# A change to a kernel

A Trainium2 kernel in raw Bass. Each change is traced through the code before it is run; then its result is given, and at the end why.

## The inputs

The reference program's inputs, by name, type and shape:

~~~text
x: float32 [4, 1024, 1024]
ctx_1024: float32 [4, 1024, 512]
L0_xattn_Wq: float32 [128, 512]
L0_xattn_bq: float32 [128]
L0_xattn_Wk: float32 [128, 512]
L0_xattn_bk: float32 [128]
L0_ffn_gate_w: float32 [32, 1024]
L0_ffn_gate_b: float32 [32]
L0_ffn_w_gate: float32 [32, 1024, 512]
L0_ffn_b_gate: float32 [32, 512]
L0_ffn_w_up: float32 [32, 1024, 512]
L0_ffn_b_up: float32 [32, 512]
L0_ffn_w_down: float32 [32, 512, 1024]
L0_ffn_b_down: float32 [32, 1024]
~~~

## The kernel

This version passes the check below. Parts that the changes do not touch are left out, as marked.

~~~python
from contextlib import ExitStack
import concourse.bass as bass
from concourse import mybir
ALU = mybir.AluOpType
ACT = mybir.ActivationFunctionType
AX_X = mybir.AxisListType.X
F32 = mybir.dt.float32
F16 = mybir.dt.float16
I32 = mybir.dt.int32
U32 = mybir.dt.uint32
P = 128
EPS = 1e-5
# ... lines 13 to 15 left out
LO, HI = 0, 1
PASSES = ((HI, HI), (HI, LO), (LO, HI))
# ... lines 18 to 27 left out
    def inc(self, instruction, by=1):
# ... lines 29 to 35 left out
def guarded(eng, cond, body):
    if cond is None or cond is True:
        body()
    elif cond is not False:
# ... lines 40 to 45 left out
def xattn_moe_kernel(nc, x, ctx_in, Wq, bq, Wk, bk, gate_w, gate_b, w_gate, b_gate, w_up, b_up,
                     w_down, b_down, acc):
    B, L, H = x.shape
    C = ctx_in.shape[2]
    D = Wq.shape[0]
    E, _, I = w_gate.shape
# ... lines 52 to 65 left out
    with ExitStack() as whole:
# ... lines 67 to 71 left out
        stage = whole.enter_context(nc.sbuf_tensor("stage", [P, RING, CHUNK], F32))
# ... lines 73 to 76 left out
        xg = whole.enter_context(nc.sbuf_tensor("xg", [P, 2 * H], F16))
# ... lines 78 to 87 left out
        def cut_hi(act, e, par, c):
            act.wait_ge(s_stage[c % RING], 32 * e + 16 * (c // RING) + 16)
            act.activation(W[:, par, HI, c * CHUNK:(c + 1) * CHUNK], stage[:, c % RING, :], ACT.Copy, scale=S_W).then_inc(s_whi, 1)
        def cut_lo(dve, e, par, c):
            dve.wait_ge(s_whi, NCHUNK * e + c + 1)
            dve.scalar_tensor_tensor(out=W[:, par, LO, c * CHUNK:(c + 1) * CHUNK], in0=stage[:, c % RING, :], scalar=S_W,
                                     in1=W[:, par, HI, c * CHUNK:(c + 1) * CHUNK], op0=ALU.mult, op1=ALU.subtract).then_inc(s_wlo, 1)
        attention_and_routing(nc, locals())
        experts(nc, locals())
def attention_and_routing(nc, g):
    B, L, H, C, D, E, T = g["B"], g["L"], g["H"], g["C"], g["D"], g["E"], g["T"]
# ... lines 99 to 102 left out
    W, stage, NCHUNK, s_wlo = g["W"], g["stage"], g["NCHUNK"], g["s_wlo"]
    with ExitStack() as ctx:
# ... lines 105 to 112 left out
        xnh = [sb("xnh", [P, 2, H], F16)[:, :, :], g["xg"][:, :].rearrange("p (a h) -> p a h", a=2)]
# ... lines 114 to 117 left out
        before = sb("before", [P, P], F32)
# ... lines 119 to 168 left out
        xs = stage[:, 2, L:]
        padding = ah[:, :, :, :].rearrange("p a b c -> p (a b c)").bitcast(I32).rearrange("p (r c) -> p r c", c=4)
        wqk_in = xs[:, :].rearrange("p (w c) -> p w c", w=2)
# ... lines 172 to 209 left out
        s_xs = sem("ln1_ready")
        s_xhi = sem("ln1_hi")
        s_xlo = sem("ln1_lo")
# ... lines 213 to 240 left out
        QK_FIRST = 3
        S_LN = (S_ROWS, 1.0)
        LN1_FIRST = range(2)
        LN1_ALONE = {0: 2, 1: 3, 2: 4, 3: 5, 5: 6, 7: 7}
        def batch(bk):
            return bk[0] + bk[1]
        def following(bk):
            return bk[0], bk[1] + 1
        def per(n, bk, offset):
            return bk[0] * n + (bk[1] * n + offset)
        def tile(bk, offset):
            return per(NT, bk, offset)
        def landed(bk, n):
            return per(8 * NT, bk, 16 * n)
        def first(bk):
            return isinstance(bk[0], int) and batch(bk) == 0
        def lagged(bk, s, lag):
            if bk is None:
                return None
            if s >= lag:
                return (bk, s - lag) if s - lag < NT else None
            return None if first(bk) else ((bk[0], bk[1] - 1), NT + s - lag)
        def quarter(bk, n):
            return early[batch(bk)][n] if bk in ((0, 0), (0, 1)) else (psE_halves + psM_halves)[n]
        def quarter_order(bk):
            return QK_ORDER[batch(bk)] if bk in ((0, 0), (0, 1)) else range(4)
        def energy_of(bk, m):
            return psM if first(bk) and m % 2 else psE
        def par(bk):
            b = batch(bk)
            return slice(b % 2, b % 2 + 1) if isinstance(b, int) else at(nc, b % 2, 1)
        def schedule(eng, step, prepare):
            prepare()
            for s in range(NT):
                step(s, (0, 0), None, None)
            for s in range(2):
                step(s, (0, 1), (0, 0), None)
            for b in range(B - 1):
                more = b < B - 2
                for s in range(2, NT):
                    step(s, (b, 1), (b, 0), more)
                for s in range(2):
                    step(s, (b, 2), (b, 1), more)
            for s in range(2, NT + 2):
                step(s, None, (B - 1, 0), None)
        def beside_product(s, b1, b2, more):
            return b1 is not None and b2 is not None and lagged(b2, s, 1) is not None and (s >= 2 or more is not False)
        def product_alone(s, b1, more):
            return b1 is None or s < 2 and more is False
        def product_of(s, b1, more):
            return psE if product_alone(s, b1, more) and s % 2 else psM
        @block.sync
        def _(sp):
            for t in range(2):
                sp.sem_inc(s_xnout[t], 16)
            def load_x(dst, sems, b, t):
                sp.dma_start(dst[:, t % 2, :], x_rows[at(nc, b, B - 1), t].rearrange("o p h -> (o p) h")).then_inc(sems[t % 2], 16)
            def load_ctx(b):
                sp.dma_start(cx[:], ctx_in[at(nc, b, B - 1)].rearrange("o (t p) c -> p (o t) c", p=P)).then_inc(s_ctx, 16)
            def load_first_ctx(pair):
                rows = ctx_in[0, pair * 2 * P:(pair + 1) * 2 * P, :]
                sp.dma_start(cx[:, 2 * pair:2 * pair + 2, :], rows.rearrange("(t p) c -> p t c", p=P)).then_inc(s_ctx0[pair], 16)
            sp.dma_start(wqk_in[:, 0, :], g["Wq"]).then_inc(s_wqk, 16)
            sp.dma_start(wqk_in[:, 1, :], g["Wk"]).then_inc(s_wqk, 16)
            for pair in range(NT // 2):
                load_first_ctx(pair)
            sp.dma_start(gate_in, g["gate_w"]).then_inc(s_small, 16)
            sp.dma_start(bqk[:, 0:1], g["bq"].rearrange("(d o) -> d o", o=1)).then_inc(s_small, 16)
            sp.dma_start(bqk[:, 1:2], g["bk"].rearrange("(d o) -> d o", o=1)).then_inc(s_small, 16)
            sp.dma_start(gb[:], g["gate_b"].rearrange("(o e) -> o e", o=1).to_broadcast([P, E])).then_inc(s_small, 16)
            for t in range(2):
                load_x(x1, s_x1, 0, t)
            sp.wait_ge(s_padfill, 2)
            half = SLOTS // P // 2
            for part in range(2):
                sp.dma_start(slots[0:SLOTS, :].rearrange("(p r) c -> p r c", p=P)[:, part * half:(part + 1) * half, :],
                             padding).then_inc(s_padout, 16)
            sp.dma_start(slots[SLOTS:SLOTS + 2 * P, :].rearrange("(o r) c -> o r c", o=1),
                         padding[0:1, 0:2 * P, :]).then_inc(s_padout, 16)
            zero = x2T[:, :, :].rearrange("p k q -> p (k q)")
            sp.dma_start(xn_rows[T // P], zero.bitcast(F16)).then_inc(s_padout, 16)
            sp.dma_start(acc_rows[T // P], zero).then_inc(s_padout, 16)
# ... lines 323 to 338 stand in the diff
                if b1 is None and s == 2:
                    for done in (s_xs, s_alo, s_xlo, s_E):
                        sp.wait_ge(done, B * NT)
                    for c in range(RING):
                        g["load_chunk"](sp, 0, c)
                def next_x1():
                    alone(sp, s_xs, tile(b1, s + 1), s_past)
                    if s < NT - 2:
                        load_x(x1, s_x1, batch(b1), s + 2)
                    else:
                        load_x(x1, s_x1, batch(following(b1)), s + 2 - NT)
                def next_ctx():
                    alone(sp, s_cT, per(NT // 2, b1, NT), s_past)
                    load_ctx(batch(b1) + 2)
                def transposes():
                    sp.wait_ge(s_alo, tile(b1, s + 1))
# ... lines 355 to 360 stand in the diff
                    transpose_x(s)
                if b1 is not None:
                    if s == 1 and b2 is not None and batch(b1) == 1:
# ... lines 364 to 370 stand in the diff
                    if s == NT - 2 and not first(b1):
                        guarded(sp, b1[0] < B - 3, next_ctx)
                if b2 is not None and s < NT:
                    n = tile(b2, s)
                    sp.wait_ge(s_x2, tile(b2, s + 1))
                    sp.dma_start(acc_rows[bass.ds(n, 1)].rearrange("o p h -> (o p) h"), xr[:, s % 2, :]).then_inc(s_x2out[s % 2], 16)
                    sp.wait_ge(s_lo2, tile(b2, s + 1))
                    sp.dma_start(xn_rows[bass.ds(n, 1)].rearrange("o p h -> (o p) h"),
                                 x2h[:, s % 2].rearrange("p h a -> p (h a)")).then_inc(s_xnout[s % 2], 16)
                    if s < NT - 2 or b1 is not None:
                        alone(sp, s_x2out[s % 2], per(8 * NT, b2, 16 * (s // 2 + 1)), s_past)
                        load_x(xr, s_xr, batch(b2 if s < NT - 2 else following(b2)), (s + 2) % NT)
                    if b1 is None and s < NT - 1:
                        sp.wait_ge(s_wlo, s - 1)
                        g["load_chunk"](sp, 0, s - 2 + RING)
            schedule(sp, step, prepare)
            for t in range(2):
                sp.wait_ge(s_xnout[t], 16 * (B * NT // 2 + 1))
            for t in range(2):
                sp.wait_ge(s_slotout[t], 16 * TOPK * (B * NT // 2))
            sp.dma_start(g["idxg"][:], slots[0:P, :]).then_inc(g["s_idxg"], 16)
            sp.wait_ge(s_wlo, NT - 2)
            g["load_chunk"](sp, 0, NT - 3 + RING)
            for t in range(2):
                sp.wait_ge(s_x2out[t], 16 * B * NT // 2)
        @block.gpsimd
        def _(pool):
            pool.memset(ident[:], 0.0).then_inc(s_const, 1)
            pool.memset(ones[:], 1.0).then_inc(s_const, 1)
            pool.memset(before[:], 1.0).then_inc(s_const, 1)
            pool.memset(upto[:], 1.0).then_inc(s_const, 1)
            pool.memset(seen[:], 0.0).then_inc(s_const, 1)
            pool.wait_ge(s_const, 5)
            pool.affine_select(out=ident[:], in_=ident[:], compare_op=ALU.not_equal, fill=1.0, base=0,
                               pattern=[[-1, P]], channel_multiplier=1).then_inc(s_const, 1)
            pool.affine_select(out=before[:], in_=before[:], compare_op=ALU.is_gt, fill=0.0, base=0,
                               pattern=[[1, P]], channel_multiplier=-1).then_inc(s_const, 1)
            pool.affine_select(out=upto[:], in_=upto[:], compare_op=ALU.is_ge, fill=0.0, base=0,
                               pattern=[[1, E]], channel_multiplier=-1).then_inc(s_const, 1)
            pool.iota(iota_i[:], pattern=[[1, E]], base=0, channel_multiplier=0).then_inc(s_const, 1)
            pool.iota(iota_ti[:], pattern=[[1, MAXT]], base=0, channel_multiplier=0).then_inc(s_const, 1)
            pool.iota(tok_i[:], pattern=[[0, 1]], base=0, channel_multiplier=1).then_inc(s_const, 1)
            pool.memset(padding, 0).then_inc(s_const, 1)
            pool.memset(x2T[:], 0.0).then_inc(s_padfill, 1)
            pool.memset(neg_half[:], -0.5).then_inc(s_const, 1)
            pool.memset(pack[:], 0).then_inc(s_const, 1)
            pool.wait_ge(s_const, 14)
            pool.iota(padding[:, :, 0].rearrange("p (a l) -> p a l", l=P), pattern=[[0, padding.shape[1] // P], [1, P]],
                      base=T, channel_multiplier=0).then_inc(s_padfill, 1)
            def inverse_root(which, nth):
# ... lines 421 to 438 stand in the diff
                if done:
                    bt, n = done
                    alone(pool, s_pack, tile(bt, n + 1), s_past)
                    for k in range(TOPK):
                        pool.indirect_dma_start(
                            out=slots[:, :], out_offset=bass.IndirectOffsetOnAxis(dest[:, n % 2, k:k + 1], 0),
                            in_=pack[:, n % 2, k, :], in_offset=None).then_inc(s_slotout[n % 2], 16)
                if b2 is not None and s < NT:
                    inverse_root(1, tile(b2, s + 1))
            schedule(pool, step, prepare)
            pool.wait_ge(g["s_idxg"], 16)
            pool.indirect_dma_start(out=g["xg"][:], out_offset=None, in_=xn_tab[:, :],
                                    in_offset=bass.IndirectOffsetOnAxis(g["idxg"][:, 0:1].bitcast(U32), 0)).then_inc(g["s_xg"], 16)
        @block.scalar
        def _(act):
            act.wait_ge(s_wT, 1)
            act.activation(WT[:, :, :, :].rearrange("p w c d -> p (w c d)"), psT[:], ACT.Copy).then_inc(s_wTev, 1)
            def context(bk, pair):
                act.wait_ge(s_cT, per(NT // 2, bk, pair + 1))
                ps = first_pairs[pair] if first(bk) else psT
                act.activation(cxT[:, :, pair * 2 * P:(pair + 1) * 2 * P].rearrange("p c (t q) -> p t c q", t=2),
                               ps[:, :].rearrange("p (t c q) -> p t c q", t=2, c=KC), ACT.Copy).then_inc(s_cTev, 1)
            def ln1_hi(bk, t):
                if t >= 2 or not first(bk):
                    act.wait_ge(s_xT[t % 2], landed(bk, t // 2))
                act.wait_ge(s_xs, tile(bk, t + 1))
                act.activation(xnh[t % 2][:, HI, :], xs[:], ACT.Copy).then_inc(s_xhi, 1)
            def prepare():
                for pair in range(NT // 2):
                    context((0, 0), pair)
                ln1_hi((0, 0), 0)
                act.wait_ge(s_wT, 2)
                act.activation(gateT[:, :, :].rearrange("p k e -> p (k e)"), psE[:, 0:KH * E], ACT.Copy).then_inc(s_wTev, 1)
                ln1_hi((0, 0), 1)
                act.wait_ge(s_padout, 16 * 5)
            def step(s, b1, b2, more):
                own = more if s < 2 else None
                late = lagged(b2, s, 1)
                def exponent():
                    act.wait_ge(s_nmx, tile(b1, s + 1))
                    act.wait_ge(s_alo, tile(b1, s))
                    act.activation(prob[:], energy_of(b1, s)[:], ACT.Exp, bias=nmx[:, 0:1], accum_out=psm[:, 0:1]).then_inc(s_exp, 1)
                def hi_parts():
                    if s >= 2 or not first(b1):
                        act.wait_ge(s_AT[s % 2], landed(b1, s // 2))
                    act.wait_ge(s_sc, tile(b1, s + 1))
                    act.activation(ah[:, s % 2, HI, :], prob[:], ACT.Copy, scale=sc[:, 0:1]).then_inc(s_ahi, 1)
                    if b2 is not None:
                        ln1_hi(b1, s)
                    elif s in LN1_ALONE:
                        ln1_hi(b1, LN1_ALONE[s])
                if beside_product(s, b1, b2, more):
                    bt, n = late
                    exponent()
                    act.wait_ge(s_xnout[n % 2], per(8 * NT, bt, 16 * (n // 2 + 1)))
                    act.wait_ge(s_xs2, tile(bt, n + 1))
                    act.activation(x2h[:, n % 2, :, HI], xs2[:], ACT.Copy, scale=S_ROWS).then_inc(s_hi2, 1)
                    act.wait_ge(s_x2T, tile(bt, n + 1))
                    act.activation(x2T[:], psT[:, :].rearrange("p (k q) -> p k q", q=P), ACT.Copy).then_inc(s_x2Tev, 1)
                    hi_parts()
                    if s in CTX_STEPS:
                        guarded(act, more, lambda: context(following(b1), s - CTX_STEPS[0]))
                    act.wait_ge(s_nv0, tile(bt, n + 1))
                    act.activation(ex[:, n % 2, :], v8[:, n % 2, 0:TOPK], ACT.Exp, bias=nv0[:, n % 2:n % 2 + 1],
                                   accum_out=es[:, n % 2:n % 2 + 1]).then_inc(s_ex, 1)
                    return
                if b1 is not None:
                    guarded(act, own, exponent)
                    if b2 is None and s - 1 in CTX_ALONE:
                        context(following(b1), s - 1)
                if late:
                    bt, n = late
                    act.wait_ge(s_xnout[n % 2], per(8 * NT, bt, 16 * (n // 2 + 1)))
                    act.wait_ge(s_xs2, tile(bt, n + 1))
                    act.activation(x2h[:, n % 2, :, HI], xs2[:], ACT.Copy, scale=S_ROWS).then_inc(s_hi2, 1)
                if b1 is not None:
                    guarded(act, own, hi_parts)
                if late:
                    act.wait_ge(s_x2T, tile(bt, n + 1))
                    act.activation(x2T[:], psT[:, :].rearrange("p (k q) -> p k q", q=P), ACT.Copy).then_inc(s_x2Tev, 1)
# ... lines 519 to 534 left out
        def _(pe):
# ... lines 536 to 558 left out
            def context(bk, pair):
                if first(bk):
                    pe.wait_ge(s_ctx0[pair], 16)
                elif pair == 0:
# ... lines 563 to 574 left out
            def queries_and_keys(bk):
                pe.wait_ge(s_cTev, per(NT // 2, bk, NT // 2))
                for n in range(4):
                    if n == 0 and not first(bk):
                        pe.wait_ge(s_exp, NT * batch(bk))
                    if n == 2 and not first(bk):
                        pe.wait_ge(s_x2, NT * (batch(bk) - 1))
                    one_quarter(bk, n)
# ... lines 583 to 585 left out
            def prepare():
# ... lines 587 to 591 left out
                for done, n in enumerate(QK_ORDER[0][:QK_FIRST]):
# ... lines 593 to 599 left out
                pe.wait_ge(s_qkev, QK_FIRST)
# ... lines 601 to 616 left out
            def both(s, b1, b2, more):
# ... lines 618 to 644 left out
                if s == NT - 1:
                    def next_batch():
                        queries_and_keys(following(b1))
# ... lines 648 to 655 left out
            def step(s, b1, b2, more):
# ... lines 657 to 661 left out
                def next_energies():
                    if s < NT - 1:
                        if b2 is not None:
                            pe.wait_ge(s_exp, tile(b1, s + 1))
                        elif s > 0:
# ... lines 667 to 672 left out
                if b2 is not None and s < NT:
# ... lines 674 to 676 left out
                    elif s > 0 or not first(b2):
# ... lines 678 to 681 left out
                if late:
                    bt, n = late
                    pe.wait_ge(s_xs2, tile(bt, n + 1))
                    transpose_words(xs2, s_x2T)
                def logits_beside(m):
                    if m == 4:
                        pe.wait_ge(s_x2Tev, tile(bt, n + 1))
                        if n >= 1 or not first(bt):
                            pe.wait_ge(s_lgev, tile(bt, n))
                    if 4 <= m < 4 + KH:
                        logits_block(m - 4)
                if b2 is not None and s < NT:
                    product(product_of(s, b1, more), b2, s, 1, range(KH // 2), logits_beside if late else None)
                elif late:
                    for m in range(4, 4 + KH):
                        logits_beside(m)
                if b1 is not None and b2 is None:
                    if s == 0:
                        one_quarter(b1, QK_ORDER[0][QK_FIRST])
                    if s in CTX_ALONE:
                        if s > 0:
                            pe.wait_ge(s_cTev, per(NT // 2, following(b1), s))
                        context(following(b1), s)
                    if s in QK_ALONE:
                        n = QK_ORDER[1][s - QK_ALONE[0]]
                        pe.wait_ge(s_cTev, per(NT // 2, following(b1), NT // 2))
                        one_quarter(following(b1), n)
                if b2 is not None and s < NT:
                    product(product_of(s, b1, more), b2, s, 1, range(KH // 2, KH)).then_inc(s_xm, 1)
                if b1 is not None:
                    if b2 is not None:
                        guarded(pe, own, next_energies)
                    if s == NT - 1:
                        pe.wait_ge(s_exp, tile(b1, NT))
                        first_energies(following(b1))
                if late:
                    rank(bt, n)
            schedule(pe, step, prepare)
            pe.wait_ge(s_seen, B * NT + 1)
            pe.matmul(psQ[0:E, 0:1], seen[:], ones[:, 0:1], start=True, stop=True).then_inc(s_tail, 1)
            pe.wait_ge(s_tailv, 1)
            pe.matmul(psR[0:E, 0:1], upto[:], ncol[:, 0:1], start=True, stop=True).then_inc(s_tail, 1)
            pe.wait_ge(s_tailv, 2)
            pe.matmul(psE[0:1, HALF:HALF + E], ncol[:, 0:1], upto[:], start=True, stop=False)
            pe.matmul(psE[0:1, HALF:HALF + E], few[:, 0:1], ident[0:E, 0:E], start=False, stop=True)
            pe.matmul(psE[0:1, 0:E], ncol[:, 0:1], upto[:], start=True, stop=True).then_inc(s_tail, 1)
            pe.matmul(psM[0:1, 0:MAXT], ones[0:E, 0:1], ge[:], start=True, stop=True).then_inc(s_tail, 1)
        @block.vector
        def _(dve):
            def link(tally, ins):
                tally.inc(ins)
                dve.wait_ge(tally.sem, tally.now())
            def every_k(row):
                return row[:, :].rearrange("p (o e) -> p o e", o=1).to_broadcast([P, TOPK, E])
            def statistics(which, src, n):
                v = Tally(s_ln[which], n * 3)
                for h in range(2):
                    v.inc(dve.bn_stats(st[:, h, :], src[:, h * HALF:(h + 1) * HALF]))
                alone(dve, v.sem, v.now(), s_past)
                link(v, dve.bn_aggr(mv[:, which, :], st[:, :, :]))
                dve.tensor_scalar(ve[:, which:which + 1], mv[:, which, 1:2], EPS, S_LN[which] ** -2, ALU.add, ALU.mult).then_inc(s_var[which], 1)
            def normalise(which, out, src, ready, n):
                dve.wait_ge(s_rstd[which], n + 1)
                dve.tensor_scalar(out, src, mv[:, which, 0:1], rstd[:, which:which + 1],
                                  ALU.subtract, ALU.mult).then_inc(ready, 1)
            def second_norm(bt, n):
                if n >= 1 or batch(bt) > 0:
                    alone(dve, s_x2T, tile(bt, n), s_past)
                normalise(1, xs2[:], xr[:, n % 2, :], s_xs2, tile(bt, n))
            first = Tally(s_once)
            dve.wait_ge(s_const, 11)
            link(first, dve.tensor_copy(iota_e[:], iota_i[:]))
            link(first, dve.tensor_scalar(ebase[:], iota_e[:], float(T), None, ALU.mult))
            link(first, dve.tensor_copy(iota_t[:], iota_ti[:]))
            link(first, dve.tensor_copy(tok[:], tok_i[:]))
            dve.memset(lg[:], 0.0).then_inc(s_ready, 1)
            dve.memset(psm[:], 0.0).then_inc(s_seen, 1)
            dve.wait_ge(s_small, 16 * 4)
            dve.wait_ge(s_wTev, 1)
            def lone_statistics(t):
                dve.wait_ge(s_x1[t % 2], 16 * (t // 2 + 1))
                statistics(0, x1[:, t % 2, :], t)
            def lone_normalise(t):
# ... lines 765 to 775 stand in the diff
                    dve.wait_ge(s_qk, per(4, bk, done + 1))
                    dve.tensor_scalar(qk[:, n // 2, n % 2 * HALF:(n % 2 + 1) * HALF], quarter(bk, n),
                                      bqk[:, n // 2:n // 2 + 1], None, ALU.add).then_inc(s_qkev, 1)
            def step(s, b1, b2, more):
                own = more if s < 2 else None
                late, latest = lagged(b2, s, 1), lagged(b2, s, 2)
                def maximum_and_norm():
                    v = Tally(s_soft, tile(b1, s) * 2)
                    dve.wait_ge(s_E, tile(b1, s + 1))
                    link(v, dve.reduce_max(mx[:, 0:1], energy_of(b1, s)[:], axis=AX_X))
                    dve.tensor_scalar(nmx[:, 0:1], mx[:, 0:1], -1.0, None, ALU.mult).then_inc(s_nmx, 1)
                    if b2 is None and s > 0:
                        lo_parts(s - 1)
                    if b2 is None and s == NT - 1:
                        queries_and_keys(following(b1))
                    if b2 is not None and s > 0:
                        second_norm(*late)
                    if b2 is not None:
                        dve.wait_ge(s_x1[s % 2], per(8 * NT, b1, 16 * (s // 2 + 1)))
                        statistics(0, x1[:, s % 2, :], tile(b1, s))
                    elif s in LN1_ALONE:
                        lone_statistics(LN1_ALONE[s])
                    dve.wait_ge(s_exp, tile(b1, s + 1))
                    link(v, dve.reciprocal(sc[:, 1:2], psm[:, 0:1]))
                    dve.tensor_scalar(sc[:, 0:1], sc[:, 1:2], S_PROB, None, ALU.mult).then_inc(s_sc, 1)
                    assert v.n == 2
                    if b2 is None:
                        if s in LN1_ALONE:
                            lone_normalise(LN1_ALONE[s])
                        if s == 0:
                            queries_and_keys(b1, range(QK_FIRST, 4))
                        return
                    if s == 0 and batch(b1) == 1:
                        dve.wait_ge(s_xlo, tile(b1, 0))
                    normalise(0, xs[:], x1[:, s % 2, :], s_xs, tile(b1, s))
                def lo_parts(s=s):
                    dve.wait_ge(s_ahi, tile(b1, s + 1))
# ... lines 813 to 823 stand in the diff
                    bt, n = late
                    dve.wait_ge(s_hi2, tile(bt, n + 1))
                    dve.scalar_tensor_tensor(out=x2h[:, n % 2, :, LO], in0=xs2[:], scalar=S_ROWS, in1=x2h[:, n % 2, :, HI],
                                             op0=ALU.mult, op1=ALU.subtract).then_inc(s_lo2, 1)
                if latest:
                    bt, n = latest
                    j = n % 2
                    v = Tally(s_slot, tile(bt, n) * 8)
                    dve.wait_ge(s_rank, tile(bt, n + 1))
                    link(v, dve.tensor_tensor(rk[:], psQ[:, 0:E], ebase[:], ALU.add))
                    link(v, dve.tensor_tensor(junk[:, :, :], oh[:, j], every_k(rk), ALU.mult))
                    v.inc(dve.tensor_reduce(dest_f[:], junk[:, :, :], AX_X, ALU.add))
                    alone(dve, v.sem, v.now(), s_past)
                    if n >= 2 or batch(bt) > 0:
                        dve.wait_ge(s_slotout[j], per(8 * NT * TOPK, bt, 16 * TOPK * (n // 2)))
                    v.inc(dve.tensor_copy(dest[:, j, :], dest_f[:]))
                    dve.wait_ge(s_ex, tile(bt, n + 1))
                    link(v, dve.reciprocal(er[:], es[:, j:j + 1]))
                    v.inc(dve.tensor_scalar(pack[:, j, :, 1].bitcast(F32), ex[:, j, :], er[:], None, ALU.mult))
                    v.inc(dve.tensor_scalar(pack[:, j, :, 2].bitcast(F32), ex[:, j, :], er[:], 1.0 / (S_ACT * S_W),
                                            ALU.mult, ALU.mult))
                    v.inc(dve.tensor_copy(pack[:, j, :, 0], tok[:].to_broadcast([P, TOPK])))
                    dve.wait_ge(v.sem, v.now())
                    dve.tensor_tensor(seen[:], seen[:], mask[:, j, :], ALU.add).then_inc(s_seen, 1)
                    dve.tensor_scalar(tok[:], tok[:], float(P), None, ALU.add).then_inc(s_pack, 1)
                    alone(dve, s_pack, tile(bt, n + 1), s_past)
                    assert v.n == 7 + 1
                if b1 is not None and (b2 is not None or s == NT - 1):
                    guarded(dve, own, lo_parts)
                if late:
                    bt, n = late
                    j = n % 2
                    v = Tally(s_top, tile(bt, n) * 4)
                    dve.wait_ge(s_lgt, tile(bt, n + 1))
                    dve.tensor_tensor(lg[:], psR[:, 0:E], gb[:], ALU.add).then_inc(s_lgev, 1)
                    alone(dve, s_lgev, tile(bt, n + 1), s_past)
                    link(v, dve.max(v8[:, j, :], lg[:]))
                    dve.tensor_scalar(nv0[:, j:j + 1], v8[:, j, 0:1], -1.0, None, ALU.mult).then_inc(s_nv0, 1)
                    link(v, dve.max_index(i8[:], v8[:, j, :], lg[:]))
                    link(v, dve.tensor_copy(i4[:], i8[:, 0:TOPK]))
                    link(v, dve.tensor_tensor(oh[:, j], every_k(iota_e),
                                              i4[:, :].rearrange("p (k o) -> p k o", o=1).to_broadcast([P, TOPK, E]), ALU.is_equal))
                    dve.tensor_reduce(mask[:, j, :], oh[:, j].rearrange("p k e -> p e k"), AX_X, ALU.add).then_inc(s_mask, 1)
                    assert v.n == 4
                if b2 is not None and s < NT:
                    dve.wait_ge(s_xr[s % 2], per(8 * NT, b2, 16 * (s // 2 + 1)))
                    dve.wait_ge(s_xm, tile(b2, s + 1))
                    dve.scalar_tensor_tensor(out=xr[:, s % 2, :], in0=product_of(s, b1, more)[:], scalar=1.0 / (S_ROWS * S_PROB),
                                             in1=xr[:, s % 2, :], op0=ALU.mult, op1=ALU.add).then_inc(s_x2, 1)
                    alone(dve, s_x2, tile(b2, s + 1), s_past)
                    statistics(1, xr[:, s % 2, :], tile(b2, s))
                    if b1 is None or s == NT - 1 or own is False:
                        second_norm(b2, s)
                    if b1 is None and s >= 3:
                        g["cut_lo"](dve, 0, 0, s - 3)
                if b1 is not None and b2 is not None and s == NT - 1:
                    guarded(dve, more, lambda: queries_and_keys(following(b1)))
            schedule(dve, step, prepare)
            z = Tally(s_once, first.n)
            dve.wait_ge(s_tail, 1)
            link(z, dve.tensor_copy(ncol[:, 3:4], psQ[0:E, 0:1]))
            link(z, dve.tensor_scalar(ge[:, 0:T // P], iota_t[:, 0:T // P], float(P), ncol[:, 3:4], ALU.mult, ALU.is_lt))
            link(z, dve.reduce_sum(ncol[:, 2:3], ge[:, 0:T // P], axis=AX_X))
            link(z, dve.scalar_tensor_tensor(out=few[:, 0:1], in0=ncol[:, 2:3], scalar=float(P), in1=ncol[:, 3:4],
                                             op0=ALU.mult, op1=ALU.subtract))
            link(z, dve.tensor_scalar(few[:, 0:1], few[:, 0:1], float(P // 2), -1.0, ALU.is_ge, ALU.mult))
            link(z, dve.tensor_scalar(few[:, 1:2], ncol[:, 2:3], float(MIN_TILES), None, ALU.is_gt))
            link(z, dve.tensor_tensor(few[:, 0:1], few[:, 0:1], few[:, 1:2], ALU.mult))
            dve.tensor_scalar(ncol[:, 0:1], ncol[:, 2:3], float(MIN_TILES), None, ALU.max).then_inc(s_tailv, 1)
            dve.wait_ge(s_tailv, 1)
            link(z, dve.tensor_scalar(ncol[:, 1:2], ncol[:, 0:1], -float(P), float(T), ALU.mult, ALU.add))
            dve.wait_ge(s_tail, 2)
            link(z, dve.tensor_copy(ncol[:, 2:3], psR[0:E, 0:1]))
            link(z, dve.tensor_scalar(ge[:], iota_t[:], ncol[:, 2:3], ncol[:, 1:2], ALU.is_ge, ALU.mult))
            dve.memset(tile_start[:], 0).then_inc(s_tailv, 1)
            dve.wait_ge(s_tailv, 2)
            dve.wait_ge(s_tail, 3)
            link(z, dve.tensor_scalar(tile_start[0:1, E + 1:E + 2], psE[0:1, E - 1:E], -1.0, None, ALU.add))
            link(z, dve.tensor_copy(full_end[0:1, 0:E], psE[0:1, HALF:HALF + E]))
            dve.tensor_copy(tile_start[0:1, 1:E + 1], psE[0:1, 0:E]).then_inc(s_tailv, 1)
            dve.wait_ge(s_tail, 4)
            link(z, dve.scalar_tensor_tensor(out=rowf[:], in0=iota_t[0:1, :], scalar=float(P), in1=psM[0:1, 0:MAXT],
                                             op0=ALU.mult, op1=ALU.add))
# ... lines 907 to 910 left out
def experts(nc, g):
    H, E, I, T = g["H"], g["E"], g["I"], g["T"]
# ... lines 913 to 915 left out
    W, stage, s_whi, s_wlo = g["W"], g["stage"], g["s_whi"], g["s_wlo"]
# ... lines 917 to 921 left out
    with ExitStack() as ctx:
# ... lines 923 to 984 left out
        def cut_hi(act, e, par, c):
# ... lines 986 to 989 left out
            act.activation(W[:, par, HI, c * CHUNK:(c + 1) * CHUNK], slot(c), ACT.Copy, scale=S_W).then_inc(s_whi, 1)
        def cut_lo(dve, e, par, c):
            dve.wait_ge(s_whi, NCHUNK * e + c + 1)
            dve.scalar_tensor_tensor(out=W[:, par, LO, c * CHUNK:(c + 1) * CHUNK], in0=slot(c), scalar=S_W,
                                     in1=W[:, par, HI, c * CHUNK:(c + 1) * CHUNK], op0=ALU.mult, op1=ALU.subtract).then_inc(s_wlo, 1)
# ... lines 995 to 1061 left out
        def _(act):
# ... lines 1063 to 1076 left out
            def step(i, e, par, t0, j, more, later, prev_guard):
# ... lines 1078 to 1102 left out
                act.activation(ahl[:, :, HI], av[:], ACT.Copy, scale=S_ACT).then_inc(s_ahi, 1)
# ... lines 1104 to 1126 left out
        def _(dve):
            def finish_y(i, tile_y, tile_idx, rows=P):
# ... lines 1129 to 1131 left out
                if rows == P:
                    dve.scalar_tensor_tensor(out=tile_y[:], in0=psY[:], scalar=weight, in1=tile_y[:],
                                             op0=ALU.mult, op1=ALU.add).then_inc(s_y, 1)
                    return
                dve.scalar_tensor_tensor(out=tile_y[0:rows, 0:HALF], in0=psY[0:rows, 0:HALF], scalar=weight,
                                         in1=tile_y[0:rows, 0:HALF], op0=ALU.mult, op1=ALU.add)
                dve.scalar_tensor_tensor(out=tile_y[0:rows, HALF:], in0=psY[P - rows:P, HALF:], scalar=weight,
                                         in1=tile_y[0:rows, HALF:], op0=ALU.mult, op1=ALU.add).then_inc(s_y, 1)
            def step(i, e, par, j, split, rows=P, rows_before=P, follows=True):
# ... lines 1141 to 1144 left out
                dve.scalar_tensor_tensor(out=gt[0:rows, :], in0=psG[0:rows, :], scalar=1.0 / (S_ROWS * S_W),
                                         in1=bias[0:rows, par, 0:I], op0=ALU.mult, op1=ALU.add).then_inc(s_gread, 1)
# ... lines 1147 to 1151 left out
                dve.tensor_tensor(gt[:], gt[:], sg[:], ALU.mult).then_inc(s_glu, 1)
                dve.wait_ge(s_U, i + 1)
                dve.scalar_tensor_tensor(out=up[0:rows, :], in0=psU[up_at:up_at + rows, :], scalar=1.0 / (S_ROWS * S_W),
                                         in1=bias[0:rows, par, I:2 * I], op0=ALU.mult, op1=ALU.add).then_inc(s_uread, 1)
# ... lines 1156 to 1159 left out
                dve.scalar_tensor_tensor(out=av[:], in0=up[:], scalar=1.0, in1=gt[:], op0=ALU.add, op1=ALU.mult).then_inc(s_act, 1)
# ... lines 1161 to 1163 left out
                dve.scalar_tensor_tensor(out=ahl[:, :, LO], in0=av[:], scalar=S_ACT, in1=ahl[:, :, HI],
                                         op0=ALU.mult, op1=ALU.subtract).then_inc(s_alo, 1)
# ... lines 1166 to 1313 left out
~~~

## The check

Each version is built for the chip and then run in the instruction-level simulator with its race detector on. The run must end, and the outputs must be finite and agree with the reference within bounds. A version can fail by a data race, a semaphore race, a deadlock, NaN or inf, wrong values, a read of memory that it has not written, or a refusal by the build. The simulator fills memory that was never written with NaN and refuses most reads of bytes that still belong to an earlier tile. The race detector takes semaphore waits and drains, with what follows from them, as order. Queue order serves between TensorE's matmuls and transposes, except in the row-tile case below; on another engine it does not order a compute instruction's write after an earlier compute instruction's read, whatever the distance. It also counts as data races, when nothing orders them, two engines on one PSUM bank and 32-partition quadrant, reads included; two matmuls from different row tiles of one tiling mode into one bank and quadrant; and two Pool instructions in which different Q7 cores both read or both write the same 16 partitions, the cores being counted from each operand's start partition. A wait on an engine's compute instruction covers its earlier compute instructions. Most reads of SBUF or PSUM bytes last written under another tensor's name are refused, padding included.

## Change 1, to the kernel above

~~~diff
--- before.py
+++ after.py
@@ -323,16 +323,19 @@
             for t in range(2):
                 load_x(xr, s_xr, 0, t)
             def prepare():
+                next_rows(0)
                 sp.wait_ge(s_cT, NT // 2)
                 load_ctx(1)
+                next_rows(1)
                 for t in LN1_FIRST:
                     lone_rows(t)
             def transpose_x(t):
                 sp.dma_start_transpose(out=XT[:, :, :, t * P:(t + 1) * P].rearrange("p a k q -> p (a k) q"),
                                        in_=xnh[t % 2].rearrange("p a h -> p (a h)")).then_inc(s_xT[t % 2], 16)
-            def lone_rows(t):
+            def next_rows(t):
                 sp.wait_ge(s_xs, t + 1)
                 load_x(x1, s_x1, (t + 2) // NT, (t + 2) % NT)
+            def lone_rows(t):
                 sp.wait_ge(s_xlo, t + 1)
                 transpose_x(t)
             def step(s, b1, b2, more):
@@ -355,6 +358,8 @@
                     sp.dma_start_transpose(out=AT[:, par(b1), :, :, s * P:(s + 1) * P].rearrange("p o a k q -> p (o a k) q"),
                                            in_=ah[:, s % 2].rearrange("p a l -> p (a l)")).then_inc(s_AT[s % 2], 16)
                     if b2 is None:
+                        if s in LN1_ALONE:
+                            lone_rows(LN1_ALONE[s])
                         return
                     sp.wait_ge(s_xlo, tile(b1, s + 1))
                     sp.wait_ge(s_xm, tile(b2, s + 1))
@@ -364,7 +369,7 @@
                         sp.wait_ge(s_cT, NT)
                         load_ctx(2)
                     if b2 is None and s in LN1_ALONE:
-                        lone_rows(LN1_ALONE[s])
+                        next_rows(LN1_ALONE[s])
                     if b2 is not None:
                         guarded(sp, more if s < 2 or s >= NT - 2 else None, next_x1)
                     guarded(sp, more if s < 2 else None, transposes)
@@ -421,18 +426,14 @@
                 pool.wait_ge(s_var[which], nth)
                 pool.tensor_tensor(out=rstd[:, which:which + 1], in0=ve[:, which:which + 1], in1=neg_half[:],
                                    op=ALU.pow).then_inc(s_rstd[which], 1)
-            def lone_rows(t):
-                inverse_root(0, t + 1)
-                pool.wait_ge(s_xhi, t + 1)
-                pool.tensor_tensor(out=xnh[t % 2][:, LO, :], in0=xs[:], in1=xnh[t % 2][:, HI, :], op=ALU.subtract).then_inc(s_xlo, 1)
             def prepare():
                 for t in LN1_FIRST:
-                    lone_rows(t)
+                    inverse_root(0, t + 1)
             def step(s, b1, b2, more):
                 if b2 is not None and first(b2) and s == 1:
                     pool.wait_ge(s_padout, 16 * 5)
                 if b2 is None and s in LN1_ALONE:
-                    lone_rows(LN1_ALONE[s])
+                    inverse_root(0, LN1_ALONE[s] + 1)
                 if b1 is not None and b2 is not None:
                     guarded(pool, more if s < 2 else None, lambda: inverse_root(0, tile(b1, s + 1)))
                 done = lagged(b2, s, 2)
@@ -765,11 +766,19 @@
                 if t > 0:
                     dve.wait_ge(s_xlo, t)
                 normalise(0, xs[:], x1[:, t % 2, :], s_xs, t)
+            def ln1_lo(bk, t):
+                dve.wait_ge(s_xhi, tile(bk, t + 1))
+                dve.scalar_tensor_tensor(out=xnh[t % 2][:, LO, :], in0=xs[:], scalar=1.0, in1=xnh[t % 2][:, HI, :],
+                                         op0=ALU.mult, op1=ALU.subtract).then_inc(s_xlo, 1)
             def prepare():
                 for t in LN1_FIRST:
                     lone_statistics(t)
+                    if t > 0:
+                        ln1_lo((0, 0), t - 1)
                     lone_normalise(t)
-                queries_and_keys((0, 0), range(QK_FIRST))
+                queries_and_keys((0, 0), range(1))
+                ln1_lo((0, 0), LN1_FIRST[-1])
+                queries_and_keys((0, 0), range(1, QK_FIRST))
             def queries_and_keys(bk, which=range(4)):
                 for done in which:
                     n = quarter_order(bk)[done]
@@ -813,11 +822,10 @@
                     dve.wait_ge(s_sc, tile(b1, s + 1))
                     dve.scalar_tensor_tensor(out=ah[:, s % 2, LO, :], in0=prob[:], scalar=sc[:, 0:1],
                                              in1=ah[:, s % 2, HI, :], op0=ALU.mult, op1=ALU.subtract).then_inc(s_alo, 1)
-                    if b2 is None:
-                        return
-                    dve.wait_ge(s_xhi, tile(b1, s + 1))
-                    dve.scalar_tensor_tensor(out=xnh[s % 2][:, LO, :], in0=xs[:], scalar=1.0, in1=xnh[s % 2][:, HI, :],
-                                             op0=ALU.mult, op1=ALU.subtract).then_inc(s_xlo, 1)
+                    if b2 is not None:
+                        ln1_lo(b1, s)
+                    elif s in LN1_ALONE:
+                        ln1_lo(b1, LN1_ALONE[s])
                 if b1 is not None:
                     guarded(dve, own, maximum_and_norm)
                 if late:
~~~

### Trace

1. The hunks, in order.
- SP `prepare`: the x1 loads move into a new `next_rows(t)` (waits `s_xs`, loads `x1`), called for t = 0, 1 ahead of `lone_rows`, which keeps the `s_xlo` wait and `transpose_x` (`xnh`, `XT`, `s_xT`).
- SP `transposes`: `lone_rows(LN1_ALONE[s])` now follows the `AT` transpose when `b2 is None`.
- SP `step`: `next_rows(LN1_ALONE[s])` stands where `lone_rows` stood.
- Pool: `lone_rows` is removed, with its `s_xhi` wait, its write of `xnh[..][:, LO, :]` and its `s_xlo` increment. `inverse_root(0, ...)` stays.
- DVE: new `ln1_lo` (waits `s_xhi`, writes `xnh` LO, increments `s_xlo`); `prepare` calls it for t = 0, 1 and splits `queries_and_keys`.
- DVE `lo_parts`: calls `ln1_lo(b1, LN1_ALONE[s])` when `b2 is None`.

2. NT and the tile map. `landed(bk, n) = per(8 * NT, bk, 16 * n)` gives NT/2 DMAs per parity and batch. `LN1_FIRST` covers tiles 0, 1 and `LN1_ALONE` maps s = 0, 1, 2, 3, 5, 7 to tiles 2, 3, 4, 5, 6, 7. Eight tiles, so NT = 8, and `s_xlo` must reach 8 by the end of batch (0, 0).

3. DVE `prepare`, by hand. t = 0: `lone_statistics(0)`, `lone_normalise(0)`, `s_xs` = 1. t = 1: `lone_statistics(1)`, then `ln1_lo((0,0), 0)` waits `s_xhi >= 1`. ACT's `ln1_hi((0, 0), 0)` needs `s_xs >= 1` and the four `context` copies, which need `s_cT` from PE, fed by `load_first_ctx`, issued before SP's `prepare`. `s_xlo` = 1; `lone_normalise(1)` waits `s_xlo >= 1`, which orders its write of `xs` after the read in `ln1_lo` and, through `s_xhi`, after ACT's read. Then the first quarter in the order, then `ln1_lo((0,0), 1)` waits `s_xhi >= 2`: ACT needs `s_wT >= 2` and `s_xs >= 2`. The PE lines that raise `s_wT` the second time are left out. Nothing printed blocks here, and `s_xlo` = 2.

4. SP `prepare`. `next_rows(0)` waits `s_xs >= 1` before `load_ctx(1)`. Does `s_xs` = 1 depend on anything SP issues later? It needs `s_x1[0] >= 16`, `s_small >= 64`, `s_wTev >= 1` and Pool's `inverse_root(0, 1)`; the loads are all issued above `prepare`. The load of tile 2 into `x1[:, 0, :]` follows `s_xs >= 1`, the increment on the normalise that last reads that half, and a wait on that instruction covers the earlier `bn_stats`. The same holds for `next_rows(1)` with `s_xs >= 2` and half 1. `s_x1[0]` reaches 32 only from that load, matching `16 * (t // 2 + 1)` for t = 2. No cycle and no unordered access.

5. Where does `lo_parts` run in batch (0, 0)? Two call sites: `if b2 is None and s > 0: lo_parts(s - 1)` inside `maximum_and_norm`, and `if b1 is not None and (b2 is not None or s == NT - 1): guarded(dve, own, lo_parts)`. The signature is `def lo_parts(s=s)`, so `lo_parts(s - 1)` looks up `LN1_ALONE[s - 1]`. The LO part of the tile normalised in step s is therefore written in step s + 1, after `dve.wait_ge(s_E, tile(b1, s + 1))`, and before that step's `lone_normalise`.

6. DVE trips, `s_xlo` against `dve.wait_ge(s_xlo, t)`.
- s = 0: `lone_normalise(2)` needs 2, has 2.
- s = 1: `lo_parts(0)` runs `ln1_lo` of tile 2, value 3; `lone_normalise(3)` needs 3.
- s = 2: tile 3, value 4; needs 4.
- s = 3: tile 4, value 5; needs 5.
- s = 4: `lo_parts(3)`, tile 5, value 6.
- s = 5: `lo_parts(4)` has no entry; `lone_normalise(6)` needs 6.
- s = 6: `lo_parts(5)`, tile 6, value 7.
- s = 7: `lo_parts(6)` has no entry; `lone_normalise(7)` needs 7; the final `lo_parts()` with s = 7 writes tile 7, value 8.
Then step (0, (0,1)) has `dve.wait_ge(s_xlo, tile(b1, 0))` = 8, met. Every tile's `xs` is read by `ln1_lo` before the next normalise overwrites it, and the wait stands between them. One engine now increments `s_xlo` throughout, so each value has one meaning.

7. Does `ln1_lo` wait on an ACT instruction that waits on later DVE work? In `lo_parts(s-1)` DVE waits `s_ahi`, writes `ah` LO (`s_alo` = s), then waits `s_xhi`. ACT's `hi_parts` of step s − 1 runs `ln1_hi(b1, LN1_ALONE[s-1])` directly after the `s_ahi` copy. It needs `s_xs >= t + 1`, raised in DVE step s − 1, and `s_xT[t % 2] >= landed(bk, t // 2)`, the transpose of tile t − 2. For t = 2 that is 16, from SP's `prepare`. For t = 4 (ACT step 2) it is 32, the transpose of tile 2, which SP issues in `transposes` of step 0 after `s_alo >= 1` and `s_xlo >= 3`, both raised in DVE step 1. For t = 7 (ACT step 7) it is 48 on `s_xT[1]`, tile 5, issued in SP step 3 after `s_xlo >= 6` from DVE step 4. Each producer lies earlier than its consumer.

8. SP trips in batch (0, 0). Step s: `next_rows(t)` waits `s_xs >= t + 1` (DVE step s), then `s_alo >= s + 1` (DVE step s + 1), the `AT` transpose, then `s_xlo >= t + 1` (the same `lo_parts` call). DVE step s + 1 needs from SP only `s_x1` for the next tile t′, loaded by `next_rows(t′ − 2)`. Tile 4 in step 2 comes from SP step 0's first lines; tile 6 in step 5 from SP step 2; tile 7 in step 7 from SP step 3. `next_rows(6)` and `next_rows(7)` load batch 1 tiles 0 and 1, as `lone_rows` did. The energies of batch (0, 0) wait on `s_qkev` and `s_exp` in the printed PE lines; some PE lines are left out. SP step 7 waits `s_xlo >= 8`, raised at the end of DVE step 7, whose `queries_and_keys(following(b1))` depends on `s_qk` from quarters fed by `load_ctx(1)`. The chain does not loop back.

9. The write of `xnh[t % 2][:, LO, :]` against the transpose of tile t − 2 that reads it. `ln1_lo` waits `s_xhi >= t + 1`; that ACT instruction followed `act.wait_ge(s_xT[t % 2], landed(bk, t // 2))`. The Trainium skill, "DMA: Bandwidth & Descriptors", states that only the full 16 means the DMA is done and warns of two DMAs in flight on one semaphore. The transpose of tile t waits `s_xlo >= t + 1`, downstream of that wait, so one DMA per `s_xT` half is in flight. The transpose reads HI and LO after `s_xlo`, which covers both writes.

10. The removed Pool waits. `pool.wait_ge(s_xhi, t + 1)` leaves Pool. Did it order the write of `rstd[:, 0]` after the previous normalise read it? `inverse_root` still waits `s_var[0] >= t + 1`, raised by `statistics` of tile t, a DVE instruction later than normalise t − 1, and a wait on it covers earlier ones. DVE's rewrite of `ve` follows `s_rstd[0] >= t` in `normalise`. In `prepare`, `mv[:, 0]` is rewritten by `bn_aggr` after `alone(dve, v.sem, ...)` on the `bn_stats`, later than normalise 0. All three stay ordered.

11. Operands and values. The `scalar_tensor_tensor` is the instruction moved out of `lo_parts`: `xs` fp32 in SBUF, `xnh` fp16, all from partition 0. `xs * 1.0 − HI` equals Pool's `xs − HI`. `xnh[1]` is a view of `xg`, HI written by ACT under that name first. Both transposes stay on the SP queue, one stream.

12. The split `queries_and_keys`. `range(1)` and `range(1, QK_FIRST)` give done = 0, 1, 2 with waits `s_qk >= 1, 2, 3`; `s_qkev` reaches 3 for PE. The inserted `s_xhi >= 2` wait could only cycle if the second `s_wT` increment needed `s_qkev >= 2`; those lines are left out, and the only printed wait is for 3, after the quarter loop.

13. Weighing. No certain fault was found: counts agree, and each wait has an earlier producer. The riskiest new access is DVE's write of `xnh` LO over bytes a transpose DMA reads, closed by `dve.wait_ge(s_xhi, tile(bk, t + 1))` behind ACT's `s_xT` wait. The open remainder is a cycle through unprinted PE lines. The forecast is a pass.

Verdict before the run: it passes the check (chance of passing: 85 in 100).

### Result

The version passed the check.

## Why change 1 passed

A near version failed with a data race:

~~~text
RaceCondition: Single-core race (core 0)
WRITE(stage) without proper synchronization with prior op READ(stage) which is DVE instruction #16, but this WRITE is only synchronized with DVE instructions through #15.
Prior Instruction I-4466 : DVE TensorScalarPtr wait:S[ln1_hi]>=1 out=[dt.float16@xnh_set:[[2048, 128], [1, 1024]]] in=[dt.float32@stage_set+5120:[[6144, 128], [1, 1024]], 1, dt.float16@xnh_set+1024:[[2048, 128], [1, 1024]]] op0=AluOpType.mult reverse0=False op1=AluOpType.subtract reverse1=False apply_transpose=False is_tensor_scalar_addr=False is_scalar_tensor_tensor=True is_tensor_tensor_scan=False negate_second_output=False  update:S[ln1_lo]++1
[cut]
~~~

From that version to this one:

~~~diff
--- before.py
+++ after.py
@@ -764,4 +764,6 @@
                 statistics(0, x1[:, t % 2, :], t)
             def lone_normalise(t):
+                if t > 0:
+                    dve.wait_ge(s_xlo, t)
                 normalise(0, xs[:], x1[:, t % 2, :], s_xs, t)
             def ln1_lo(bk, t):
@@ -813,4 +815,6 @@
                             queries_and_keys(b1, range(QK_FIRST, 4))
                         return
+                    if s == 0 and batch(b1) == 1:
+                        dve.wait_ge(s_xlo, tile(b1, 0))
                     normalise(0, xs[:], x1[:, s % 2, :], s_xs, tile(b1, s))
                 def lo_parts(s=s):
~~~

The change moves the last reader of `xs` for each first-batch tile from Pool to VectorE: `ln1_lo` reads `xs` (a slice of `stage`), and the next `normalise(0, xs[:], ...)` overwrites it from the same queue. The rule comes from the check and the message: outside TensorE, queue order does not order a compute instruction's write after an earlier compute instruction's read; only waits and drains, with what follows from them, do.

The near version lacked both `s_xlo` waits. Its message names the read: I-4466, a `scalar_tensor_tensor` on `stage` with `wait:S[ln1_hi]>=1` and `update:S[ln1_lo]++1`, which is `ln1_lo((0, 0), 0)` in `prepare`. The writer is cut off; it is likely `lone_normalise(1)`, whose only wait would be on `s_rstd[0]`. That chain runs through Pool back to `s_var[0]`, raised by #15, the last instruction of `lone_statistics(1)`, one short of the read at #16.

`if t > 0: dve.wait_ge(s_xlo, t)` closes it, since `ln1_lo` of tile t − 1 raises `s_xlo` to t. The wait already stood in the passing kernel, where it ordered the write after Pool's read. The second wait, `dve.wait_ge(s_xlo, tile(b1, 0))` = 8, precedes the first write of batch 1; its removal alone is not run. The simulator pass does not settle behaviour on the chip.

The trace in hindsight. Steps 3 and 6 decided it: they set each `dve.wait_ge(s_xlo, t)` between `ln1_lo` and the next write of `xs`; the values 1 to 8 recount correctly. Step 8 is false in two places, and neither changes the verdict. No printed line shows the energies of batch (0, 0) waiting on `s_exp`: the printed wait in `next_energies` stands under `if b2 is not None`, and the one at `s == NT - 1` precedes the energies of the following batch. DVE step s + 1 also needs more from SP than `s_x1`: through `s_ahi` and `s_xhi` it depends on the transposes counted by `s_AT` and `s_xT`, which SP issues in earlier steps. The rule of step 5, LO written in step s + 1, fails for tile 7, which is written in step 7 itself, as step 6 counts.

Step 13 ranked the `xnh` LO write as riskiest; the near version's run shows that the `xs` overwrite races once the `s_xlo` waits are removed, and no run shown removes the wait that guards the `xnh` write. Steps 3, 8 and 12 rested on left-out PE lines (`s_wT`, the energies), and NT = 8 in step 2 was inferred from `LN1_ALONE`. The run ended, which settles the doubt of steps 3 and 12 about a cycle through `s_wT` and `s_qkev` in the simulator.

To carry over. When a read of a shared buffer moves onto the engine that next overwrites it (here `xs`, from Pool to VectorE), check that a wait on the reader's own increment or on a later compute instruction's of that engine, or a drain, still stands between the read and the write; outside TensorE the check does not take queue order as ordering a compute instruction's write after an earlier compute instruction's read.
